# A change to a kernel

A Trainium2 kernel in raw Bass. Each change is traced through the code before it is run; then its result is given, and at the end why.

## The inputs

The reference program's inputs, by name, type and shape:

~~~text
x: float32 [2, 512, 128]
ctx_1024: float32 [2, 77, 128]
mask_BxS2_ik0: int32 [2, 77]
L0_xattn_Wq: float32 [128, 128]
L0_xattn_Wk: float32 [128, 128]
L0_xattn_Wv: float32 [128, 128]
L0_xattn_Wo: float32 [128, 128]
L0_ffn_ln1_w: float32 [128]
L0_ffn_ln1_b: float32 [128]
L0_ffn_q_w: float32 [128, 128]
L0_ffn_q_b: float32 [128]
L0_ffn_k_w: float32 [128, 128]
L0_ffn_k_b: float32 [128]
L0_ffn_v_w: float32 [128, 128]
L0_ffn_v_b: float32 [128]
L0_ffn_o_w: float32 [128, 128]
L0_ffn_o_b: float32 [128]
L0_ffn_ln2_w: float32 [128]
L0_ffn_ln2_b: float32 [128]
L0_ffn_router_w: float32 [128, 16]
L0_ffn_fc1_w: float32 [16, 128, 512]
L0_ffn_fc1_b: float32 [16, 512]
L0_ffn_fc2_w: float32 [16, 512, 128]
L0_ffn_fc2_b: float32 [16, 128]
L1_xattn_Wq: float32 [128, 512]
L1_xattn_Wk: float32 [128, 512]
L1_xattn_Wv: float32 [128, 512]
L1_xattn_Wo: float32 [512, 128]
L1_xattn_bo: float32 [128]
L1_ffn_Wqkv: float32 [384, 128]
L1_ffn_bqkv: float32 [384]
L1_ffn_Wo: float32 [128, 128]
L1_ffn_bo: float32 [128]
L1_ffn_g1: float32 [128]
L1_ffn_be1: float32 [128]
L1_ffn_g2: float32 [128]
L1_ffn_be2: float32 [128]
L1_ffn_Wg: float32 [8, 128]
L1_ffn_W1: float32 [8, 128, 512]
L1_ffn_b1: float32 [8, 512]
L1_ffn_W2: float32 [8, 512, 128]
L1_ffn_b2: float32 [8, 128]
L2_xattn_Wq: float32 [1024, 128]
L2_xattn_Wk: float32 [1024, 128]
L2_xattn_Wv: float32 [1024, 128]
L2_xattn_Wu: float32 [128, 1024]
L2_xattn_bu: float32 [128]
L2_xattn_qn_w: float32 [64]
L2_xattn_qn_b: float32 [64]
L2_xattn_kn_w: float32 [64]
L2_xattn_kn_b: float32 [64]
L2_ffn_norm1_w: float32 [128]
L2_ffn_norm2_w: float32 [128]
L2_ffn_wq: float32 [128, 128]
L2_ffn_wk: float32 [128, 128]
L2_ffn_wv: float32 [128, 128]
L2_ffn_wo: float32 [128, 128]
L2_ffn_router_w: float32 [128, 8]
L2_ffn_sh_gate: float32 [128, 256]
L2_ffn_sh_up: float32 [128, 256]
L2_ffn_sh_down: float32 [256, 128]
L2_ffn_e_gate: float32 [8, 128, 256]
L2_ffn_e_up: float32 [8, 128, 256]
L2_ffn_e_down: float32 [8, 256, 128]
L3_xattn_Wq: float32 [1024, 128]
L3_xattn_Wk: float32 [1024, 128]
L3_xattn_Wv: float32 [1024, 128]
L3_xattn_Wo: float32 [128, 1024]
L3_xattn_bo: float32 [128]
L3_ffn_gate_v: float32 [8, 128]
L3_ffn_gate_g: float32 [8]
L3_ffn_gate_b: float32 [8]
L3_ffn_w1_v: float32 [8, 512, 128]
L3_ffn_w1_g: float32 [8, 512]
L3_ffn_b1: float32 [8, 512]
L3_ffn_w2_v: float32 [8, 128, 512]
L3_ffn_w2_g: float32 [8, 128]
L3_ffn_b2: float32 [8, 128]
~~~

## The kernel

This version passes the check below. Parts that the changes do not touch are left out, as marked.

~~~python
from contextlib import ExitStack
import numpy as np
import concourse.bass as bass
from concourse import mybir
ALU = mybir.AluOpType
ACT = mybir.ActivationFunctionType
F32 = mybir.dt.float32
BF16 = mybir.dt.bfloat16
I32 = mybir.dt.int32
AX_X = mybir.AxisListType.X
P = 128
B = 2
S = 512
TB = S // P
NT = B * TB
KV = 77
BANK = 512
# ... lines 18 to 22 left out
HALF, CHUNKS = 8 * KV, 5
# ... lines 24 to 30 left out
MOE = [
    dict(E=16, C=4, act=ACT.Gelu, W=1028),
    dict(E=8, C=4, act=ACT.Relu, W=1028),
    dict(E=8, C=2, act=ACT.Silu, W=768),
    dict(E=8, C=4, act=ACT.Silu, W=1028),
]
# ... lines 37 to 42 stand in the diff
    p = np.arange(P)
    f = np.float32
    return {
        "ident": np.eye(P, dtype=f),
        "headmask": (p[:, None] // DS == np.arange(HS)).astype(f),
        "halfmask": (p[:, None] // 64 == np.arange(2)).astype(f),
        "later": np.triu(np.ones((P, P), f), 1) * f(-1e30),
        "before": np.triu(np.ones((P, P), f)),
        "firstness": np.broadcast_to(16.0 - np.arange(16, dtype=f), (P, 16)),
        "neghalf": np.full((P, 16), -0.5, f),
        "ones": np.ones((P, P), f),
# ... lines 54 to 59 stand in the diff
    row = lambda v: np.broadcast_to(v.reshape(1, -1), (P, v.size))
    blocks = dict(constants())
    blocks["ctxT"] = inp["ctx_1024"].transpose(2, 0, 1).reshape(P, B * KV)
    for l in range(4):
# ... lines 64 to 80 left out
        if l == 0:
# ... lines 82 to 87 left out
            blocks["m0_b2"] = inp[m + "fc2_b"]
        if l == 1:
            blocks["h_wqkv"] = inp[m + "Wqkv"].T
            blocks["h_wo"] = inp[m + "Wo"].T
# ... lines 92 to 97 stand in the diff
                blocks["s2_" + k[1] + "_w"] = inp[m + k]
            blocks["s2_norm1"], blocks["s2_norm2"] = col(inp[m + "norm1_w"]), col(inp[m + "norm2_w"])
            blocks["m2_router"] = inp[m + "router_w"]
        if l == 3:
# ... lines 102 to 108 left out
def expert_layout(inp):
    up = lambda w: w
    down = lambda w: w.reshape(w.shape[0], -1, P, P).transpose(0, 2, 1, 3).reshape(w.shape[0], P, -1)
    bias = lambda v: v.reshape(v.shape[0], 4, P).transpose(0, 2, 1)
# ... lines 113 to 120 left out
    out.append(np.concatenate([inp[m + "w1_v"].transpose(0, 2, 1), down(inp[m + "w2_v"].transpose(0, 2, 1)), bias(inp[m + "b1"])], 2))
    return out
def cuts(at):
    return [at[n][0] + at[n][2] for n in ("x0_wo", "m0_b2", "m1_b2", "m2_router", "m3_b2")]
# ... lines 125 to 131 stand in the diff
            return ctx.enter_context(nc.sbuf_tensor(name, shape, dt))
        def sem(name):
            return ctx.enter_context(nc.semaphore(name))
        def sems(names):
            return [sem(n) for n in names.split()]
        ends = cuts(at)
        held = sb("held", [P, ends[-1]])
        def w(name, lo=0, hi=None):
            a, r, c = at[name]
            return held[0:r, a + lo:a + (c if hi is None else hi)]
        x_res = sb("x_res", [P, NT * P])
        r_res = sb("r_res", [P, NT * P])
# ... lines 144 to 150 left out
        var = sb("var", [P, 4, 16])
        rstd = sb("rstd", [P, 4, 16])
        small = sb("small", [P, 4, 64])
        arena = sb("arena", [P, ARENA])
# ... lines 155 to 160 stand in the diff
        act_pad = sb("act_pad", [P, 4])
        psum = ctx.enter_context(nc.psum_tensor("psum", [P, 8 * BANK], F32))
        def bank(n, lo, hi, rows=P):
            return psum[0:rows, n * BANK + lo:n * BANK + hi]
# ... lines 165 to 173 left out
        X = take(dict(qT=8192, E=4 * CHUNKED, PT=3 * CHUNKED, sq=2048, xn=NT * P))
# ... lines 175 to 187 left out
        U = take(dict(P=16 * S, q=8 * S, k=8 * S, v0=TB * HS * 32, top=32, mp=48, rest=16, xn=S, lg=NT * 16, gap=32,
# ... lines 189 to 204 left out
        M = take(dict(h=2 * 2048, s=2048, w2n=1024, s2=8 * P, diag=8 * P, gv=P, gwT=8, ga=P, gb=P, gc=P,
                      m12=256, pre=256, tot=16, mk=256, gT=NT * P, gates=NT * 16))
        logits, xn_moe = U["lg"], values_out_all[:, 1280:1280 + NT * P]
        gates = M["gates"].rearrange("p (t e) -> p t e", t=NT)
# ... lines 209 to 212 left out
        D = take(dict(past_M=12032, w=2 * 1028, xin=4 * P, xe=2 * P, h=2 * 512, y=4 * P, back=16 * P, loc=256, slot=64))
        ranks, row_sums = D["xin"][:, 0:P], D["xin"][:, 2 * P:2 * P + 64]
        chosen = [D["back"][:, n * 1024:(n + 1) * 1024] for n in range(2)]
        W0 = [wexp[:, 0, :], wexp[:, 1, :], D["w"][:, 0:1028], D["w"][:, 1028:2056]]
# ... lines 217 to 224 left out
        a_ps, a_ok, w_ps, w_ok, vw_ps, vw_ok, pads_ok, bias_ok, ext_ok = sems(
            "a_ps a_ok w_ps w_ok vw_ps vw_ok pads_ok bias_ok ext_ok")
        sc_ps, e_sub, e_exp, e_inv, e_mul, pT_ps, pT_ok, y_ps, x_done = sems(
            "sc_ps e_sub e_exp e_inv e_mul pT_ps pT_ok y_ps x_done")
        a_stat, a_rstd, h0_ok, b_xn, s_xTp, s_xT, qkv_ps = sems(
            "a_stat a_rstd h0_ok b_xn s_xTp s_xT qkv_ps")
        ones_set, wide_set, pj_ps, hi_ok, v_in_ok = sems("ones_set wide_set pj_ps hi_ok v_in_ok")
        k_split, q_split, n_in = sems("k_split q_split n_in")
        part_out = [sem(f"part_out{n}") for n in range(B)]
        rep_in = [sem(f"rep_in{n}") for n in range(4)]
        top_in = [sem(f"top_in{n}") for n in range(2)]
        us_ps, us_ok, ut_ps, ut_ok, uo_ps, ov_ok, top_ok = sems("us_ps us_ok ut_ps ut_ok uo_ps ov_ok top_ok")
        t_ccT, t_ccS, t_y = sems("t_ccT t_ccS t_y")
        m_stat, m_rstd, m_xn, m_xTp, m_xT, lg_ps, lg_ok = sems("m_stat m_rstd m_xn m_xTp m_xT lg_ps lg_ok")
        g_sub, g_exp, g_m, g_loc, gate_ok, gT_ps, gT_ok, b2_ps, b2_ok = sems(
            "g_sub g_exp g_m g_loc gate_ok gT_ps gT_ok b2_ps b2_ok")
        w_in = [sem(f"w_in{n}") for n in range(2)]
        h_ps, h_ok, sg_ok, h2_ok, ye_ps, acc_ok, w2n_ok = sems("h_ps h_ok sg_ok h2_ok ye_ps acc_ok w2n_ok")
        n_sq, n_max, n_inv, n_pow, n_ok, n_gv, n_gvT, n_diag, n_row, n_s2 = sems(
            "n_sq n_max n_inv n_pow n_ok n_gv n_gvT n_diag n_row n_s2")
        w0_in = [sem(f"w0_in{n}") for n in range(4)]
        d_stored = [sem(f"d_stored{n}") for n in range(4)]
        d_back = [sem(f"d_back{n}") for n in range(4)]
# ... lines 248 to 253 stand in the diff
            return bass.ds(i * P + j * S, P)
        class Steps:
            def __init__(self, eng, semaphore):
                self.eng, self.sem, self.base, self.n, self.i, self.per = eng, semaphore, 0, 0, None, 0
# ... lines 258 to 261 left out
                self.base, self.n, self.i = self.base + trips * self.per, 0, None
            def then(self, instruction):
                self.n += 1
# ... lines 265 to 276 stand in the diff
        FIRST_HALF = [0, 16, 24, 40]
        FIRST_A, FIRST_W = [0, 4, 6, 6], [0, 4, 6, 10]
        KEYS_PS = [0, 1, 1, 2]
# ... lines 280 to 398 left out
        def load_count(l, e, side):
            before = 16 * (WB[l][side] + 1) - 8 * side
# ... lines 401 to 447 left out
        def _(sp):
# ... lines 449 to 481 left out
            def load_group(u, x):
# ... lines 483 to 485 left out
                for n in range(3):
                    rows = slice(24 * n, 24 * n + 24)
# ... lines 488 to 497 left out
            def selfattn(u):
                store_split(u, 0)
                sp.wait_ge(ones_set, u + 1)
# ... lines 501 to 515 left out
                                load(2, side, side)
            selfattn(0)
            sp.wait_ge(uo_ps, 4 * 2 * GROUPS)
            for side in range(2, 4):
# ... lines 520 to 532 stand in the diff
                    selfattn(1)
                else:
                    for side in range(2):
                        load(l, side, side)
                with sp.Fori(0, (n - 2) // 2) as i:
                    for side in range(2):
                        sp.wait_ge(ye_ps, i * 4 + (2 + KB[l] + 2 * side + 2))
                        load(l, i * 2 + (side + 2), side)
                if n % 2:
                    sp.wait_ge(ye_ps, 2 + KB[l] + 2 * (n - 2))
                    load(l, n - 1, 0)
            block_done(sp, 8)
            sp.dma_start(out.rearrange("(t p) d -> p t d", p=P),
                         x_res[:, :].rearrange("p (t d) -> p t d", d=P)).then_inc(stored, 16)
            sp.wait_ge(stored, 16)
        @block.gpsimd
        def _(pool):
# ... lines 550 to 644 left out
            def queues():
                pool.wait_ge(slots_ok, 1)
                for side in range(4):
                    pool.wait_ge(d_stored[side], 16 * (1 + E0 // 4))
                for g, n in returns():
                    pool.indirect_dma_start(
# ... lines 651 to 656 stand in the diff
                gv = small[0:8, 0, 33:34]
                step.then(pool.tensor_tensor(gv, gv, half[0:8, 0:1], ALU.pow))
                pool.tensor_tensor(gv, gv, w("m3_gate_g"), ALU.mult).then_inc(n_pow, 1)
            def row_norms3():
# ... lines 661 to 664 left out
            def experts3():
                pool.wait_ge(n_s2, 2)
                with pool.Fori(0, 4) as i:
                    for side in range(2):
                        pool.wait_ge(w_in[side], i * 16 + 16 * (WB[3][side] + 1))
# ... lines 670 to 675 left out
            for l in range(4):
# ... lines 677 to 680 left out
                    selfattn(l // 2)
                if l in (1, 3):
                    all_tokens(m_stat, MOE_AT[l] + 1, m_rstd)
                if l == 0:
# ... lines 685 to 690 stand in the diff
                elif l == 3:
                    router_norm3()
                    row_norms3()
                    experts3()
        @block.scalar
        def _(act):
            act.sem_inc(h_ok, 4)
            act.sem_inc(d_h, 2)
# ... lines 699 to 740 left out
            def xattn(l):
# ... lines 742 to 756 left out
                if l == 2:
                    def square(n):
# ... lines 759 to 880 left out
            def gating(l):
                E_ = MOE[l]["E"]
# ... lines 883 to 895 left out
            def turned_gates(l):
                E_ = MOE[l]["E"]
                act.wait_ge(gT_ps, [1, 2, 0, 3][l])
                act.activation(gatesT[0:E_, :], psum[0:E_, GB[l] * BANK:(GB[l] + 2) * BANK], ACT.Copy).then_inc(gT_ok, 1)
            def experts(l):
                m = MOE[l]
                n, func = m["E"], m["act"]
                def hidden(e, side, b):
                    if l == 2:
                        for c in range(2):
                            act.wait_ge(h_ps, e * 8 + (HPB[l] + 4 * b + c + 1))
                            act.wait_ge(h2_ok, e * 4 + (2 * b + c + 1))
                            act.activation(sg[:, b, c * BANK:(c + 1) * BANK], bank(c, 0, BANK), func).then_inc(sg_ok, 1)
                        return
                    for c in range(4):
                        act.wait_ge(h_ps, e * 8 + (HPB[l] + 4 * b + c + 1))
                        if c == 0:
                            act.wait_ge(ye_ps, e * 2 + (2 + KB[l] + b - 1))
                        kw = dict(bias=wexp[:, side, 1024 + c:1025 + c])
                        if l == 3:
                            if c == 0:
                                act.wait_ge(w2n_ok, e + 1)
                            kw["scale"] = s1_now[:, side, c:c + 1]
                        act.activation(hT[:, b, c * BANK:(c + 1) * BANK], bank(c, 0, BANK), func, **kw).then_inc(h_ok, 1)
                act.preload_act_table(func)
                hidden(0, 0, 0)
                hidden(0, 0, 1)
                if l == 2:
                    gating(l)
                    act.preload_act_table(func)
                hidden(1, 1, 0)
                if l != 2:
                    gating(l)
                hidden(1, 1, 1)
                with act.Fori(0, n // 2 - 1) as i:
                    for side in range(2):
                        for b in range(B):
                            hidden(i * 2 + (side + 2), side, b)
                if l == 2:
# ... lines 935 to 940 stand in the diff
                act.activation(M["gv"][0:8, :], w("m3_gate_v"), ACT.Square, accum_out=small[0:8, 0, 32:33]).then_inc(n_gv, 1)
                act.wait_ge(n_gvT, 1)
                act.activation(M["gwT"], bank(7, 0, 8), ACT.Copy).then_inc(n_gv, 1)
            def norm_rows3():
                for n in range(2):
                    act.wait_ge(n_row, n + 1)
                    act.activation(M["s2"][:, n * BANK:(n + 1) * BANK], bank(4 + n, 0, BANK), ACT.Copy).then_inc(n_s2, 1)
            def experts0():
                def activate(e, side, i):
                    act.wait_ge(d_H, e + 1)
                    act.wait_ge(w0_in[side], i * 16 + 16)
                    for c in range(4):
                        last = act.activation(D["h"][:, side % 2 * BANK + c * P:side % 2 * BANK + (c + 1) * P],
                                              bank(2 + side % 2, c * P, (c + 1) * P), ACT.Gelu,
                                              bias=W0[side][:, 1024 + c:1025 + c])
                    last.then_inc(d_h, 1)
# ... lines 957 to 965 left out
            for l in range(4):
# ... lines 967 to 969 left out
                elif l == 3:
                    norms3()
                    moe_input(l)
# ... lines 973 to 983 stand in the diff
            dve.sem_inc(h2_ok, 4)
            dve.sem_inc(acc_ok, 2)
            dve.sem_inc(d_xe, 2)
            dve.sem_inc(x_done, 2)
            dve.sem_inc(d_y, 2)
            for side in range(4):
                dve.sem_inc(d_stored[side], 16)
            def mask_term():
                dve.wait_ge(in_mask, 16)
                step.then(dve.tensor_copy(mask_f, mask_i[:, :, :].rearrange("p b n -> p (b n)")))
                mask = mask_f.rearrange("p (b n) -> p b n", b=B).unsqueeze(2).broadcast_to([P, B, 2, 4 * KV])
                dve.tensor_scalar(ext, mask, 1.0, MASKED, ALU.subtract, ALU.mult).then_inc(ext_ok, 1)
# ... lines 996 to 1027 left out
            def wide(v, n=TB):
                return v.unsqueeze(1).broadcast_to([P, n, P])
# ... lines 1030 to 1033 left out
            def centre_weights():
                held_in(dve, 3)
                for v in (by_head(w("x2_wq")), by_head(w("x2_wk"))):
                    step.then(dve.tensor_reduce(small[:, 1, 0:16], v, AX_X, ALU.add))
                    step.then(dve.tensor_scalar(small[:, 1, 16:32], small[:, 1, 0:16], 1.0 / 64, None, ALU.mult))
                    step.then(dve.tensor_tensor(v, v, small[:, 1, 16:32].unsqueeze(2).broadcast_to([P, 16, 64]),
                                                ALU.subtract))
                dve.memset(small[:, 1, 63:64], 0.0).then_inc(centred, 1)
# ... lines 1042 to 1212 left out
            def selfattn(u):
# ... lines 1214 to 1231 left out
                def projected(b):
                    r_, x_ = (v[:, b * S:(b + 1) * S] for v in (r_res, x_res))
# ... lines 1234 to 1243 left out
                def routed(b):
                    E_ = MOE[l]["E"]
# ... lines 1246 to 1273 left out
            def experts_input(l, src):
# ... lines 1275 to 1283 left out
                E_ = MOE[l]["E"]
# ... lines 1285 to 1297 left out
            def two_token():
# ... lines 1299 to 1332 left out
                for b in range(B):
                    r_ = r_res[:, b * S:(b + 1) * S]
# ... lines 1335 to 1339 left out
            def norms3():
# ... lines 1341 to 1343 left out
                dve.tensor_scalar(M["gv"][0:8, :], w("m3_gate_v"), small[0:8, 0, 33:34], None, ALU.mult).then_inc(n_pow, 1)
# ... lines 1345 to 1350 left out
            def top_mask(dst, src, n, shape):
                bc = lambda v: v.unsqueeze(2).broadcast_to(shape)
                best = small[:, 0, 0:NT] if n == 0 else small[:, 0, 8:16]
                first = small[:, 0, 16:24]
                step.then(dve.tensor_reduce(best, src, AX_X, ALU.max))
                step.then(dve.tensor_tensor(dst, src, bc(best), ALU.is_equal))
                step.then(dve.tensor_tensor(dst, dst, w("firstness", 0, shape[2]).unsqueeze(1).broadcast_to(shape), ALU.mult))
                step.then(dve.tensor_reduce(first, dst, AX_X, ALU.max))
                step.then(dve.tensor_tensor(dst, dst, bc(first), ALU.is_equal))
            def gating(l):
                E_ = MOE[l]["E"]
                shape = [P, NT, E_]
                n = NT * E_
                bc = lambda v: v.unsqueeze(2).broadcast_to(shape)
                t3 = lambda v: v[:, 0:n].rearrange("p (t e) -> p t e", e=E_)
# ... lines 1366 to 1377 stand in the diff
                    dve.tensor_tensor(G_, ga, gb, ALU.add).then_inc(gate_ok, 1)
                else:
                    m1, m2 = (M["m12"][:, k * n:k * n + n] for k in range(2))
                    top_mask(t3(m1), LG, 0, shape)
                    step.then(dve.scalar_tensor_tensor(M["gc"][:, 0:n], m1, FMIN, logits[:, 0:n], ALU.mult, ALU.add))
                    top_mask(t3(m2), gc, 1, shape)
                    dve.tensor_tensor(gc, LG, bc(small[:, 0, 0:NT]), ALU.subtract).then_inc(g_sub, 1)
# ... lines 1385 to 1388 left out
                if l == 0:
                    m12 = M["m12"].rearrange("p (k t e) -> p k t e", k=2, t=NT)
                    pre = M["pre"].rearrange("p (k t e) -> p k t e", k=2, t=NT)
# ... lines 1392 to 1394 left out
                    dve.tensor_tensor(M["tot"], pre[:, 0, NT - 1, :], m12[:, 0, NT - 1, :], ALU.add).then_inc(g_m, 1)
                    dve.wait_ge(g_loc, 1)
                    step.then(dve.scalar_tensor_tensor(M["mk"], bank(0, 0, 2 * n), float(CAPACITY), M["m12"], ALU.is_le, ALU.mult))
# ... lines 1398 to 1400 left out
                if l == 2:
                    step.then(dve.tensor_reduce(small[:, 0, 0:NT], gc, AX_X, ALU.max))
                    dve.tensor_tensor(gc, gc, bc(small[:, 0, 0:NT]), ALU.subtract).then_inc(g_sub, 1)
                    dve.wait_ge(g_exp, 3)
                    step.then(dve.tensor_tensor(M["ga"][:, 0:n], m1, m2, ALU.add))
                    step.then(dve.tensor_tensor(ga, ga, gc, ALU.mult))
                    step.then(dve.tensor_reduce(total, ga, AX_X, ALU.add))
                    step.then(dve.reciprocal(total, total))
                    step.then(dve.tensor_tensor(G_, ga, bc(total), ALU.mult))
# ... lines 1410 to 1415 stand in the diff
                dve.wait_ge(gate_ok, [1, 2, 0, 3][l])
                dve.tensor_tensor(acc[:, :], acc[:, :], psum[:, BB[l] * BANK:(BB[l] + 2) * BANK], ALU.add).then_inc(b2_ok, 1)
                dve.wait_ge(b2_ok, [1, 2, 0, 3][l])
            def gates0():
                E_ = E0
                n = NT * E_
                shape = [P, NT, E_]
                bc = lambda v: v.unsqueeze(2).broadcast_to(shape)
                ga = M["ga"][:, 0:n].rearrange("p (t e) -> p t e", e=E_)
                G_ = gates[:, :, 0:E_]
# ... lines 1426 to 1428 left out
                step.then(dve.tensor_tensor(q3(M["pre"]), q3(M["mk"]),
                                            w("queue").unsqueeze(1).broadcast_to([P, 2 * NT, E_]), ALU.mult))
                step.then(dve.tensor_tensor(M["pre"], M["pre"], D["loc"], ALU.add))
                step.then(dve.tensor_reduce(place, q3(M["pre"]), AX_X, ALU.add))
                dve.tensor_copy(slot_i[:, 0:16], place).then_inc(slots_ok, 1)
                step.then(dve.tensor_tensor(M["ga"], M["mk"][:, 0:n], M["mk"][:, n:2 * n], ALU.add))
                step.then(dve.tensor_tensor(M["ga"], M["ga"], M["gc"], ALU.mult))
# ... lines 1436 to 1439 left out
                dve.tensor_tensor(G_, ga, bc(total), ALU.mult).then_inc(gate_ok, 1)
                dve.wait_ge(gate_ok, 1)
                mk4 = M["mk"].rearrange("p (k t e) -> p k t e", k=2, t=NT)
                for k in range(2):
# ... lines 1444 to 1450 stand in the diff
                        return
                    for c in range(2):
                        dve.wait_ge(sg_ok, e * 4 + (2 + 2 * b + c + 1))
                        dve.wait_ge(h_ps, e * 8 + (HPB[l] + 4 * b + 2 + c + 1))
                        if c == 0:
                            dve.wait_ge(ye_ps, e * 2 + (2 + KB[l] + b - 1))
                        dve.tensor_tensor(hT[:, b, c * BANK:(c + 1) * BANK], sg[:, b, c * BANK:(c + 1) * BANK],
                                          bank(2 + c, 0, BANK), ALU.mult).then_inc(h2_ok, 1)
                def gather(e, side, b):
                    dve.wait_ge(ye_ps, e * 2 + (2 + KB[l] + b + 1))
                    dve.wait_ge(acc_ok, e * 2 + (2 + KB[l] + b - 1))
                    for t in range(TB):
                        a = acc[:, b * S + t * P:b * S + t * P + P]
                        last = dve.scalar_tensor_tensor(a, bank(4 + b, t * P, t * P + P),
                                                        gflat[:, bass.ds(e + (b * TB + t) * 16, 1)], a, ALU.mult, ALU.add)
                    last.then_inc(acc_ok, 1)
# ... lines 1467 to 1474 stand in the diff
                def features(e, side, i):
                    dve.wait_ge(d_T, e + 1)
                    dve.tensor_scalar(D["xe"][:, side % 2 * P:(side % 2 + 1) * P], bank(side % 2, 0, P),
                                      w("s0_ln2_w"), w("s0_ln2_b"), ALU.mult, ALU.add).then_inc(d_xe, 1)
                def answer(e, side, i):
                    dve.wait_ge(d_O, e + 1)
                    dve.wait_ge(d_stored[side], i * 16 + 16)
                    dve.tensor_copy(D["y"][:, side * P:(side + 1) * P], bank(4 + side % 2, 0, P)).then_inc(d_y, 1)
                def selected(e, side, i):
                    if not isinstance(e, int) or e > 1:
                        dve.wait_ge(d_T, e - 1)
# ... lines 1486 to 1507 left out
                        last = dve.scalar_tensor_tensor(a, D["back"][:, n * P:(n + 1) * P], D["slot"][:, 48 + n:49 + n], a,
                                                        ALU.mult, ALU.add)
# ... lines 1510 to 1514 left out
            def last_norm():
# ... lines 1516 to 1521 left out
                dve.tensor_tensor(x_res[:, :], x_res[:, :], r_res[:, :], ALU.add).then_inc(f_done, 1)
                dve.wait_ge(f_done, 1)
            for l in range(4):
                xattn(l)
                if l == 1:
                    two_token()
                elif l == 3:
                    moe_input(l)
# ... lines 1530 to 1540 stand in the diff
        def _(pe):
            pe.sem_inc(ye_ps, 2)
            ident = w("ident")
            mm, turn = pe.matmul, pe.transpose
            def prep(l):
                L = XATTN[l]
                G, NH, dh = L["G"], L["H"], L["dh"]
                wk, wv, wo, cT = (w(n) for n in (f"x{l}_wk", f"x{l}_wv", f"x{l}_wo", "ctxT"))
                keys, values, out_rows = prepared(l)
                held_in(pe, [0, 2, 3, 4][l])
# ... lines 1551 to 1556 stand in the diff
                    pe.wait_ge(centred, 1)
                    for b in range(B):
                        for n in range(2):
                            last = mm(bank(2 * b + n, 0, BANK, KV), cT[:, b * KV:(b + 1) * KV],
# ... lines 1561 to 1573 left out
                def slot(entry):
                    n = entry - (2 if l == 2 else 3)
                    if n >= 0:
                        kind, i = kinds[n], n % len(parts)
# ... lines 1578 to 1613 left out
            def xattn(l):
# ... lines 1615 to 1660 left out
                Q = qT_all.rearrange("p (b g t) -> p b g t", b=B, g=8)
                rows = halves_of(keys_of_tokens[:, 0:len(prep_parts(l)) * HALF], l)
                VW = halves_of(values_out_all[:, 0:len(prep_parts(l)) * CHUNKED], l, CHUNKED)
                def scores(n, at):
# ... lines 1665 to 1669 left out
                    for lo, hi, g in pieces(l == 2):
                        tokens = Q[:, b, 4 * half + g, i * P:(i + 1) * P] if l == 2 else xT_all[:, t * P:(t + 1) * P]
                        last = mm(psum[:, first + lo:first + hi], tokens, rows[:, b, half, lo:hi], start=True, stop=True)
                    if l == 0:
                        flat = ext[:, b].rearrange("p r n -> p (r n)")
                        for lo, hi, _ in pieces(False):
                            last = mm(psum[:, first + lo:first + hi], ident_bf[:, :], flat[:, lo:hi], start=False, stop=True,
                                      skip_group_check=True)
# ... lines 1678 to 1734 left out
            def selfattn(u):
# ... lines 1736 to 1759 left out
                def turned_scores(c, k):
# ... lines 1761 to 1767 left out
                    if u == 0:
                        last = mm(bank(first, lo, lo + P), later_bf[:, :], ident_bf[:, :], start=False, stop=True,
                                  skip_group_check=True)
# ... lines 1771 to 1792 left out
                def values(n):
# ... lines 1794 to 1801 left out
                    for j in range(4):
                        last = mm(psum[32 * j:32 * j + 32, 7 * BANK + lo:8 * BANK], v_wide[b][:, kt, 4 * g + j, :],
                                  p_self[:, n // 2 % 2, kt % 2, j, lo:S], start=(kt == 0), stop=(kt == TB - 1),
                                  skip_group_check=True)
# ... lines 1806 to 1818 left out
                    turn_tiles(t_bank("tokens", b), xn_moe, b, ut_ps)
                def router(b):
                    E_ = MOE[l]["E"]
# ... lines 1822 to 1875 left out
            def experts_input(l, src):
# ... lines 1877 to 1879 left out
                E_ = MOE[l]["E"]
# ... lines 1881 to 1903 left out
            def norms3():
                held_in(pe, 4)
                pe.wait_ge(n_pow, 2)
                turn(bank(7, 0, 8), M["gv"][0:8, :], ident[0:8, 0:8]).then_inc(n_gvT, 1)
# ... lines 1908 to 1913 left out
            def gating(l):
                E_ = MOE[l]["E"]
                if l == 0:
                    pe.wait_ge(g_m, 1)
                    mm(bank(0, 0, 256), w("before"), M["m12"], start=True, stop=True)
                    mm(bank(0, 0, 256), w("ones"), M["pre"], start=False, stop=True, skip_group_check=True)
                    mm(bank(0, P, 256), w("ones"), M["tot"].unsqueeze(1).broadcast_to([P, NT, E_]),
                       start=False, stop=True, skip_group_check=True).then_inc(g_loc, 1)
# ... lines 1922 to 1927 stand in the diff
                pe.wait_ge(gate_ok, n)
                for t in range(NT):
                    last = turn(psum[0:E_, GB[l] * BANK + t * P:GB[l] * BANK + (t + 1) * P], gates[:, t, 0:E_], ident)
                last.then_inc(gT_ps, 1)
            def biases(l):
                E_ = MOE[l]["E"]
                n = [1, 2, 0, 3][l]
                pe.wait_ge(gT_ok, n)
                for t in range(NT):
                    last = mm(psum[:, BB[l] * BANK + t * P:BB[l] * BANK + (t + 1) * P], gatesT[0:E_, t * P:(t + 1) * P],
                              w(f"m{l}_b2"), start=True, stop=True)
                last.then_inc(b2_ps, 1)
                if l == 0:
                    pe.wait_ge(b2_ok, n)
            def experts(l):
                m = MOE[l]
                C = m["C"]
                def hidden(e, side, b):
                    if b == 0:
                        pe.wait_ge(w_in[side], load_count(l, e, side))
                    for c in range(4):
                        if l != 2:
                            pe.wait_ge(h_ok, e * 8 + (HB[l] + 4 * b + c + 1))
                        elif c < 2:
                            pe.wait_ge(sg_ok, e * 4 + (2 * b + c + 1))
                        else:
                            pe.wait_ge(h2_ok, e * 4 + (2 * b + c - 2 + 3))
                        mm(bank(c, 0, BANK), wexp[:, side, c * P:(c + 1) * P], xT_all[:, b * S:(b + 1) * S],
                           start=True, stop=True).then_inc(h_ps, 1)
                def output(e, side, b):
                    if l == 2:
                        pe.wait_ge(h2_ok, e * 4 + (4 + 2 * b + 2))
                    else:
                        pe.wait_ge(h_ok, e * 8 + (4 + HB[l] + 4 * b + 4))
                    pe.wait_ge(acc_ok, e * 2 + (KB[l] + b + 1))
                    if l == 3:
                        pe.wait_ge(w2n_ok, e + 1)
                    for t in range(TB):
                        for c in range(C):
                            down = w2n[:, side, c * P:(c + 1) * P] if l == 3 else wexp[:, side, BANK + c * P:BANK + (c + 1) * P]
                            last = mm(bank(4 + b, t * P, (t + 1) * P), hT[:, b, c * BANK + t * P:c * BANK + (t + 1) * P], down,
                                      start=(c == 0), stop=(c == C - 1))
                    last.then_inc(ye_ps, 1)
                if l == 2:
                    pe.wait_ge(ut_ok, t_count(1, "tokens", B - 1))
                    pe.wait_ge(us_ok, s_count(1, "router", B - 1))
                else:
                    pe.wait_ge(m_xT, l + 1)
                    pe.wait_ge(lg_ok, l // 2 + 1)
                expert_order(pe, l, hidden, output, lambda late: gating(l) if late else None)
            def experts0():
# ... lines 1979 to 1985 left out
                def hidden(e, side, i):
                    pe.wait_ge(w0_in[side], i * 16 + 16)
                    pe.wait_ge(d_xe, e + 3)
                    pe.wait_ge(d_h, e + 1)
                    for c in range(4):
                        last = mm(bank(2 + side % 2, c * P, (c + 1) * P), W0[side][:, c * P:(c + 1) * P],
                                  D["xe"][:, side % 2 * P:(side % 2 + 1) * P], start=True, stop=True)
                    last.then_inc(d_H, 1)
                def output(e, side, i):
                    pe.wait_ge(d_h, e + 3)
                    pe.wait_ge(d_y, e + 1)
                    for c in range(4):
                        last = mm(bank(4 + side % 2, 0, P), D["h"][:, side % 2 * BANK + c * P:side % 2 * BANK + (c + 1) * P],
                                  W0[side][:, BANK + c * P:BANK + (c + 1) * P], start=(c == 0), stop=(c == 3))
                    last.then_inc(d_O, 1)
# ... lines 2001 to 2006 left out
            for l in range(4):
# ... lines 2008 to 2010 left out
                elif l == 3:
                    norms3()
                    moe_input(l)
# ... lines 2014 to 2024 stand in the diff
    inp = {k: np.asarray(v) for k, v in inputs.items()}
    blocks = layout(inp)
    at, first = {}, 0
    for name, block in blocks.items():
        at[name] = (first, block.shape[0], block.shape[1])
        first += block.shape[1]
    packed = np.zeros((P, first), np.float32)
    for name, block in blocks.items():
        a, rows, cols = at[name]
        packed[0:rows, a:a + cols] = block
    mask = np.ascontiguousarray(np.broadcast_to(np.tile(inp["mask_BxS2_ik0"], (1, 4)), (P, B, 4 * KV)))
    arrays = {"x": np.ascontiguousarray(inp["x"].reshape(B * S, P)), "mask": mask, "packed": packed}
# ... lines 2037 to 2049 stand in the diff
~~~

## The check

Each version is built for the chip and then run in the instruction-level simulator with its race detector on. The run must end, and the outputs must be finite and agree with the reference within bounds. A version can fail by a data race, a semaphore race, a deadlock, NaN or inf, wrong values, a read of memory that it has not written, or a refusal by the build. The simulator fills memory that was never written with NaN and refuses most reads of bytes that still belong to an earlier tile.

## Change 1, to the kernel above

~~~diff
--- before.py
+++ after.py
@@ -37,6 +37,7 @@
 CAPACITY = 2 * -(-B * S // 16)
 E0 = 16
 SLOTS = E0 * CAPACITY
+TILES1 = B * S // P + 8 - 1
 assert CAPACITY == P
 HS, DS = 16, 8
 def constants():
@@ -54,6 +55,15 @@
         "nought": np.zeros((P, CHUNKED - HALF), f),
         "places": np.broadcast_to(np.arange(1, P + 1, dtype=f), (P, P)),
         "queue": np.broadcast_to(np.arange(E0, dtype=f) * CAPACITY - 1, (P, E0)),
+    }
+def queue_constants():
+    e = np.arange(8)
+    wide = lambda v: np.broadcast_to(np.asarray(v, np.float32).reshape(1, -1), (P, np.size(v)))
+    return {
+        "r_steps": wide(P * e),
+        "r_ahead": wide(P * (e[None, :] < e[:, None])),
+        "r_within": wide(e[None, :] <= e[:, None]),
+        "r_tile": wide(np.arange(16)),
     }
 def layout(inp):
     col = lambda v: v.reshape(-1, 1)
@@ -92,6 +102,7 @@
             for k in ("bqkv", "bo", "g1", "be1", "g2", "be2"):
                 blocks["h_" + k] = row(inp[m + k])
             blocks["m1_router"] = inp[m + "Wg"].T
+            blocks.update(queue_constants())
             blocks["m1_b2"] = inp[m + "b2"]
         if l == 2:
             for k in ("wq", "wk", "wv", "wo"):
@@ -125,7 +136,7 @@
 def row_layout(inp):
     w1, w2 = inp["L3_ffn_w1_v"], inp["L3_ffn_w2_v"]
     return np.concatenate([w1.reshape(8, 4, P, P).transpose(0, 2, 1, 3).reshape(8, P, 4 * P), w2], 2)
-def program(nc, x, mask, packed, experts, rows, out, answers, parts_q, parts_k, at):
+def program(nc, x, mask, packed, experts, rows, zeros, out, answers, queued, parts_q, parts_k, at):
     ctx = ExitStack()
     with ctx:
         def sb(name, shape, dt=F32):
@@ -155,6 +166,7 @@
         pool_pad = sb("pool_pad", [P, 8])
         n_sum = sb("n_sum", [P, 40])
         slot_i = sb("slot_i", [P, 16], I32)
+        tile_e = sb("tile_e", [P, 16], I32)
         s1_now = sb("s1_now", [P, 2, 4])
         ident_bf = sb("ident_bf", [P, P], BF16)
         later_bf = sb("later_bf", [P, P], BF16)
@@ -248,6 +260,8 @@
         slots_ok, d_hot = sems("slots_ok d_hot")
         d_T, d_xe, d_H, d_h, d_O, d_y, d_done = sems("d_T d_xe d_H d_h d_O d_y d_done")
         f_stat, f_rstd, f_done = sems("f_stat f_rstd f_done")
+        cleared, tiles_ok, sent = sems("cleared tiles_ok sent")
+        q_in = [sem(f"q_in{n}") for n in range(4)]
         t1_e, t1_p, t1_av = sems("t1_e t1_p t1_av")
         block = ctx.enter_context(nc.Block())
         def tile(i, j):
@@ -265,12 +279,13 @@
                 instruction.then_inc(self.sem, 1)
                 at = self.base + self.n
                 self.eng.wait_ge(self.sem, at if self.i is None else self.i * self.per + at)
+        AFTER0, HELD0, STORED0, BACK0 = E0, 2 + E0, 16 * (1 + E0 // 4), 16 * 4
         GROUPS, TICKS, LEAD = 4 * B, 8 * 4 * B, 12
         ROWS = 72
-        KB = [2 * n for n in np.cumsum([0, 0, 8, 9, 8]).tolist()]
-        HB = [0, 0, 64, 64, 128]
+        KB = [2 * n for n in np.cumsum([0, 0, 0, 9, 8]).tolist()]
+        HB = [0, 0, 0, 0, 64]
         HPB = [4 * n for n in KB]
-        WB = [[0, 0], [0, 0], [4, 4], [9, 8]]
+        WB = [[0, 0], [0, 0], [0, 0], [5, 4]]
         GB, BB = [6, 6, 6, 6], [6, 6, 6, 6]
         XT = [2, 4, 2, 2]
         HALVES = [16, 8, 16, 16]
@@ -520,13 +535,36 @@
                 load0(side, side)
             for e in range(8):
                 sp.dma_start(rows3[:, e, :], rows[e]).then_inc(n_in, 16)
+            sp.dma_start(queued, zeros).then_inc(cleared, 16)
             with sp.Fori(0, E0 // 4 - 1) as i:
                 for k in range(4):
                     load_ahead(i * 4 + k, k)
                     store_answer(i * 4 + k, k)
             for k in range(4):
                 store_answer(E0 - 4 + k, k)
-            for l in range(1, 4):
+            def queues1():
+                def weights(j):
+                    e = sp.value_load(tile_e[0:1, j:j + 1], min_val=0, max_val=7)
+                    src = experts[1].rearrange("e p n -> p e n")[:, bass.ds(e, 1), :]
+                    sp.dma_start(W0[j % 4].unsqueeze(1), src).then_inc(w0_in[j % 4], 16)
+                def tokens(j):
+                    sp.dma_start(D["xin"][:, j % 4 * P:(j % 4 + 1) * P], queued[j * P:(j + 1) * P, :]).then_inc(q_in[j % 4], 16)
+                sp.wait_ge(tiles_ok, 1)
+                for j in range(4):
+                    weights(j)
+                sp.wait_ge(sent, 16 * NT)
+                for j in range(4):
+                    tokens(j)
+                for j in range(TILES1):
+                    if j + 4 < TILES1:
+                        sp.wait_ge(d_T, AFTER0 + j + 1)
+                        tokens(j + 4)
+                        sp.wait_ge(d_O, AFTER0 + j + 1)
+                        weights(j + 4)
+                    sp.wait_ge(d_y, HELD0 + j + 1)
+                    sp.dma_start(answers[j * P:(j + 1) * P, :], D["y"][:, j % 4 * P:(j % 4 + 1) * P]).then_inc(d_stored[j % 4], 16)
+            queues1()
+            for l in range(2, 4):
                 n = MOE[l]["E"] + (l == 2)
                 sp.wait_ge(ye_ps, 2 + KB[l])
                 if l == 2:
@@ -651,6 +689,18 @@
                         D["back"][:, n * P:(n + 1) * P], None, answers,
                         bass.IndirectOffsetOnAxis(ap=slot_i[:, n:n + 1], axis=0))\
                         .then_inc(d_back[g], 16)
+            def queues1():
+                pool.wait_ge(cleared, 16)
+                pool.wait_ge(m_xn, 2 + B)
+                pool.wait_ge(slots_ok, 2)
+                for t in range(NT):
+                    pool.indirect_dma_start(queued, bass.IndirectOffsetOnAxis(ap=slot_i[:, t:t + 1], axis=0),
+                                            r_res[:, t * P:(t + 1) * P], None).then_inc(sent, 16)
+                for side in range(4):
+                    pool.wait_ge(d_stored[side], STORED0 + 16 * len(range(side, TILES1, 4)))
+                for t in range(NT):
+                    pool.indirect_dma_start(D["back"][:, t * P:(t + 1) * P], None, answers,
+                                            bass.IndirectOffsetOnAxis(ap=slot_i[:, t:t + 1], axis=0)).then_inc(d_back[t // TB], 16)
             def router_norm3():
                 held_in(pool, 4)
                 pool.wait_ge(n_max, 2)
@@ -685,6 +735,7 @@
                     queues()
                 elif l == 1:
                     inverse_norms()
+                    queues1()
                     all_tokens(f_stat, 1, f_rstd)
                     for b in range(B):
                         rsqrt(rstd[0:KV, 1 + b, :], var[0:KV, 1 + b, :], kvar_ok, b + 1, krstd_ok)
@@ -935,6 +986,17 @@
                     for b in range(B):
                         hidden(n, 0, b)
                 act.preload_act_table(ACT.Exp)
+            def experts1():
+                turned_gates(1)
+                for j in range(TILES1):
+                    act.wait_ge(w0_in[j % 4], 16 * (E0 // 4 + j // 4 + 1))
+                    if j >= 2:
+                        act.wait_ge(d_O, AFTER0 + j - 1)
+                    for c in range(4):
+                        act.wait_ge(d_H, AFTER0 + 4 * j + c + 1)
+                        act.activation(D["h"][:, j % 2 * BANK + c * P:j % 2 * BANK + (c + 1) * P],
+                                       bank(2 + j % 2, c * P, (c + 1) * P), ACT.Relu,
+                                       bias=W0[j % 4][:, 1024 + c:1025 + c]).then_inc(d_h, 1)
             def norms3():
                 held_in(act, 4)
                 block_done(act, 7)
@@ -973,11 +1035,13 @@
                     norm_rows3()
                 else:
                     selfattn(l // 2)
-                if l:
-                    experts(l)
-                else:
+                if l == 0:
                     gating(l)
                     experts0()
+                elif l == 1:
+                    experts1()
+                else:
+                    experts(l)
         @block.vector
         def _(dve):
             step = Steps(dve, dve_step)
@@ -1366,12 +1430,8 @@
                 LG, ga, gb, gc = t3(logits), t3(M["ga"]), t3(M["gb"]), t3(M["gc"])
                 G_ = gates[:, :, 0:E_]
                 total = small[:, 0, 24:32]
-                if l in (1, 3):
-                    dve.wait_ge(lg_ok, l // 2 + 1)
-                if l == 1:
-                    top_mask(ga, LG, 0, shape)
-                    dve.tensor_copy(G_, ga).then_inc(gate_ok, 1)
-                elif l == 3:
+                if l == 3:
+                    dve.wait_ge(lg_ok, 2)
                     top_mask(ga, LG, 0, shape)
                     step.then(dve.scalar_tensor_tensor(M["gc"][:, 0:n], M["ga"][:, 0:n], FMIN, logits[:, 0:n], ALU.mult, ALU.add))
                     top_mask(gb, gc, 1, shape)
@@ -1410,6 +1470,65 @@
                     step.then(dve.memset(gates[:, :, E_:E_ + 1], 1.0))
                 if l != 2:
                     add_biases(l)
+            def places1():
+                n, E_ = NT * 8, 8
+                shape = [P, NT, E_]
+                t3 = lambda v: v[:, 0:n].rearrange("p (t e) -> p t e", e=E_)
+                e8 = lambda v: v.rearrange("p (e k) -> p e k", k=8)
+                square = [P, 8, 8]
+                m, pre, ga = t3(M["m12"]), t3(M["pre"]), t3(M["ga"])
+                tiles_of, start = small[:, 0, 32:40], small[:, 0, 40:48]
+                ended = small[:, 1, 32:40]
+                dve.wait_ge(lg_ok, 1)
+                top_mask(m, t3(logits), 0, shape)
+                step.then(dve.memset(pre[:, 0, :], 0.0))
+                for t in range(1, NT):
+                    step.then(dve.tensor_tensor(pre[:, t, :], pre[:, t - 1, :], m[:, t - 1, :], ALU.add))
+                dve.tensor_tensor(M["tot"][:, 0:E_], pre[:, NT - 1, :], m[:, NT - 1, :], ALU.add).then_inc(g_m, 1)
+                dve.tensor_copy(gates[:, :, 0:E_], m).then_inc(gate_ok, 1)
+                dve.wait_ge(g_loc, 2)
+                step.then(dve.tensor_tensor(e8(M["mk"][:, 0:64]), bank(0, n, n + 8).unsqueeze(2).broadcast_to(square),
+                                            w("r_steps").unsqueeze(1).broadcast_to(square), ALU.is_gt))
+                step.then(dve.tensor_reduce(tiles_of, e8(M["mk"][:, 0:64]), AX_X, ALU.add))
+                each = tiles_of.unsqueeze(1).broadcast_to(square)
+                step.then(dve.tensor_tensor(e8(M["mk"][:, 64:128]), e8(w("r_ahead")), each, ALU.mult))
+                step.then(dve.tensor_reduce(start, e8(M["mk"][:, 64:128]), AX_X, ALU.add))
+                step.then(dve.tensor_tensor(ga, t3(bank(0, 0, n)), start.unsqueeze(1).broadcast_to(shape), ALU.add))
+                step.then(dve.tensor_tensor(ga, ga, m, ALU.mult))
+                step.then(dve.tensor_reduce(small[:, 0, 48:56], ga, AX_X, ALU.add))
+                dve.tensor_scalar(slot_i[:, 0:NT], small[:, 0, 48:56], 1.0, None, ALU.subtract).then_inc(slots_ok, 1)
+                step.then(dve.tensor_tensor(e8(M["mk"][:, 128:192]), e8(w("r_within")), each, ALU.mult))
+                step.then(dve.tensor_reduce(ended, e8(M["mk"][:, 128:192]), AX_X, ALU.add))
+                past = M["pre"][:, P:2 * P].rearrange("p (j e) -> p j e", e=8)
+                step.then(dve.tensor_tensor(past, ended.unsqueeze(1).broadcast_to([P, 16, 8]),
+                                            w("r_tile").unsqueeze(2).broadcast_to([P, 16, 8]), ALU.is_le))
+                step.then(dve.tensor_reduce(small[:, 1, 40:56], past, AX_X, ALU.add))
+                dve.tensor_scalar(tile_e[:, 0:16], small[:, 1, 40:56], 7.0, None, ALU.min).then_inc(tiles_ok, 1)
+            def experts1():
+                def features(j):
+                    dve.wait_ge(d_T, AFTER0 + j + 1)
+                    if j >= 2:
+                        dve.wait_ge(d_H, AFTER0 + 4 * (j - 1))
+                    dve.tensor_copy(D["xe"][:, j % 2 * P:(j % 2 + 1) * P], bank(j % 2, 0, P)).then_inc(d_xe, 1)
+                def answer(j):
+                    dve.wait_ge(d_O, AFTER0 + j + 1)
+                    if j >= 4:
+                        dve.wait_ge(d_stored[j % 4], STORED0 + 16 * (j // 4))
+                    dve.tensor_copy(D["y"][:, j % 4 * P:(j % 4 + 1) * P], bank(4 + j % 2, 0, P)).then_inc(d_y, 1)
+                places1()
+                centre_weights()
+                dve.wait_ge(sent, 16 * NT)
+                add_biases(1)
+                features(0)
+                features(1)
+                for j in range(TILES1):
+                    if j + 2 < TILES1:
+                        features(j + 2)
+                    answer(j)
+                for b in range(B):
+                    r_ = r_res[:, b * S:(b + 1) * S]
+                    dve.wait_ge(d_back[b], BACK0 + 16 * TB)
+                    step.then(dve.tensor_tensor(r_, r_, D["back"][:, b * S:(b + 1) * S], ALU.add))
             def add_biases(l):
                 acc = r_res if l == 1 else x_res
                 dve.wait_ge(b2_ps, [1, 2, 0, 3][l])
@@ -1444,7 +1563,7 @@
                     step.then(dve.tensor_tensor(mk4[:, k], mk4[:, k], G_, ALU.mult))
                 step.then(dve.tensor_reduce(D["slot"][:, 48:64], q3(M["mk"]), AX_X, ALU.add))
             def experts(l):
-                acc = r_res if l == 1 else x_res
+                acc = x_res
                 gflat = M["gates"]
                 def product(e, side, b):
                     if l != 2:
@@ -1467,8 +1586,6 @@
                 def gates_ready(late):
                     if not late:
                         gating(l)
-                        if l == 1:
-                            centre_weights()
                 expert_order(dve, l, product, gather, gates_ready)
                 dve.wait_ge(acc_ok, 2 + KB[l + 1])
             def experts0():
@@ -1530,11 +1647,13 @@
                     norm_rows3()
                 else:
                     selfattn(l // 2)
-                if l:
-                    experts(l)
-                else:
+                if l == 0:
                     gating(l)
                     experts0()
+                elif l == 1:
+                    experts1()
+                else:
+                    experts(l)
                 if l == 1:
                     last_norm()
         @block.tensor
@@ -1551,6 +1670,9 @@
                 if l == 1:
                     pe.wait_ge(d_h, 2 + E0)
                     pe.wait_ge(d_y, 2 + E0)
+                elif l == 2:
+                    pe.wait_ge(d_y, HELD0 + TILES1)
+                    pe.wait_ge(b2_ok, 2)
                 elif l:
                     pe.wait_ge(acc_ok, 2 + KB[l])
                 if l == 2:
@@ -1922,6 +2044,47 @@
                 elif l != 2:
                     turned_gates(l)
                     biases(l)
+            def places1():
+                n = NT * 8
+                pe.wait_ge(g_m, 2)
+                mm(bank(0, n, n + 8), w("ones"), M["tot"][:, 0:8], start=True, stop=True)
+                mm(bank(0, 0, n), w("before"), M["m12"][:, 0:n], start=True, stop=True)
+                mm(bank(0, 0, n), w("ones"), M["pre"][:, 0:n], start=False, stop=True, skip_group_check=True).then_inc(g_loc, 1)
+            def experts1():
+                def turned(j):
+                    pe.wait_ge(q_in[j % 4], 16 * (j // 4 + 1))
+                    if j >= 2:
+                        pe.wait_ge(d_xe, HELD0 + j - 1)
+                    turn(bank(j % 2, 0, P), D["xin"][:, j % 4 * P:(j % 4 + 1) * P], ident).then_inc(d_T, 1)
+                def hidden(j):
+                    pe.wait_ge(w0_in[j % 4], 16 * (E0 // 4 + j // 4 + 1))
+                    pe.wait_ge(d_xe, HELD0 + j + 1)
+                    if j >= 2:
+                        pe.wait_ge(d_h, HELD0 + 4 * (j - 1))
+                    for c in range(4):
+                        mm(bank(2 + j % 2, c * P, (c + 1) * P), W0[j % 4][:, c * P:(c + 1) * P],
+                           D["xe"][:, j % 2 * P:(j % 2 + 1) * P], start=True, stop=True).then_inc(d_H, 1)
+                def output(j):
+                    if j >= 2:
+                        pe.wait_ge(d_y, HELD0 + j - 1)
+                    for c in range(4):
+                        pe.wait_ge(d_h, HELD0 + 4 * j + c + 1)
+                        last = mm(bank(4 + j % 2, 0, P), D["h"][:, j % 2 * BANK + c * P:j % 2 * BANK + (c + 1) * P],
+                                  W0[j % 4][:, BANK + c * P:BANK + (c + 1) * P], start=(c == 0), stop=(c == 3))
+                    last.then_inc(d_O, 1)
+                places1()
+                turned_gates(1)
+                biases(1)
+                pe.wait_ge(slots_ok, 2)
+                turned(0)
+                turned(1)
+                hidden(0)
+                for j in range(TILES1):
+                    if j + 2 < TILES1:
+                        turned(j + 2)
+                    if j + 1 < TILES1:
+                        hidden(j + 1)
+                    output(j)
             def turned_gates(l):
                 E_ = MOE[l]["E"]
                 n = [1, 2, 0, 3][l]
@@ -2014,11 +2177,13 @@
                     norm_rows3()
                 else:
                     selfattn(l // 2)
-                if l:
-                    experts(l)
-                else:
+                if l == 0:
                     gating(l)
                     experts0()
+                elif l == 1:
+                    experts1()
+                else:
+                    experts(l)
 def kernel(**inputs):
     import concourse.bacc as bacc
     from concourse.bass_utils import run_bass_kernel_spmd
@@ -2037,13 +2202,15 @@
     for l, e in enumerate(expert_layout(inp)):
         arrays[f"experts{l}"] = np.ascontiguousarray(e)
     arrays["rows"] = np.ascontiguousarray(row_layout(inp))
+    arrays["zeros"] = np.zeros((TILES1 * P, P), np.float32)
     nc = bacc.Bacc("TRN2", target_bir_lowering=False, num_devices=1)
     ap = {n: nc.dram_tensor(n, a.shape, mybir.dt.from_np(a.dtype), kind="ExternalInput").ap() for n, a in arrays.items()}
     out = nc.dram_tensor("out", (B * S, P), F32, kind="ExternalOutput").ap()
     answers = nc.dram_tensor("answers", (SLOTS, P), F32, kind="Internal").ap()
+    queued = nc.dram_tensor("queued", (TILES1 * P, P), F32, kind="Internal").ap()
     parts_q = nc.dram_tensor("parts_q", (2, B, 3 * P, S), BF16, kind="Internal").ap()
     parts_k = nc.dram_tensor("parts_k", (2, B, 3, 3 * P, S), BF16, kind="Internal").ap()
-    program(nc, ap["x"], ap["mask"], ap["packed"], [ap[f"experts{l}"] for l in range(4)], ap["rows"], out, answers,
-            parts_q, parts_k, at)
+    program(nc, ap["x"], ap["mask"], ap["packed"], [ap[f"experts{l}"] for l in range(4)], ap["rows"], ap["zeros"], out, answers,
+            queued, parts_q, parts_k, at)
     r = run_bass_kernel_spmd(nc, [arrays], core_ids=[0])
     return r.results[0]["out"].reshape(B, S, P)
~~~

### Trace

1. The diff, hunk by hunk.
 - `TILES1` = 8+8-1 = 15. `queue_constants` adds 8+64+64+16 = 152 columns, placed before `m1_b2`.
 - New `zeros` input, DRAM `queued` (15*128 rows), SBUF `tile_e`, and semaphores `cleared tiles_ok sent` plus `q_in[4]`.
 - `AFTER0`=16, `HELD0`=18, `STORED0`=80, `BACK0`=64. `KB`, `HB` and `WB` lose layer 1.
 - SP: zeroes `queued`; `queues1` loads weights into `W0` and tokens into `D["xin"]`, and stores `D["y"]`.
 - Pool: `queues1` scatters `r_res` and gathers `D["back"]`.
 - ACT: `experts1` reads banks 2/3 and writes `D["h"]`.
 - DVE: `places1` reads bank 0 and writes `slot_i` and `tile_e`; `experts1` reads banks 0/1, 4/5 and 6/7.
 - PE: new wait before `prep(2)`, then `places1` and `experts1` on banks 0-7.
 - Layer 1 dispatch is changed on ACT, DVE and PE.

2. Do the rebased counters fit? `KB` = 2*[0,0,0,9,17] = [0,0,0,18,34]. `HPB[3]` = 72, which is layer 2's 9 experts times 8 `h_ps`. `HB[3]` = 0, because layer 2 does not increment `h_ok` and layer 1 no longer does. `WB[3]` = [5,4]: nine loads over two sides. Layer 3's `lg_ok` stays 2. These close.

3. Do the bases of the reused counters hold? `d_xe`, `d_h` and `d_y` start at 2 and gain 16, giving `HELD0` = 18. `d_T`, `d_H` and `d_O` gain 16 with no visible seed. `d_stored` starts at 16 and gains 64, giving 80. Each `w0_in` gains 4*16, so tile 0 waits for 80. `g_m`, `g_loc` and `slots_ok` reach 1 in layer 0 and 2 here. `gate_ok`, `gT_ok` and `b2_ok` keep 2 for l=1. All agree.

4. Is the placement arithmetic right? `w("before")` counts tokens at or before p in a tile, and `w("ones")` times `pre` adds earlier tiles, so the rank starts at 1. `r_steps` compares the count with 0,128,...,896, giving ceil(count/128), at most 8. `r_ahead[e,k]` = 128 for k<e, giving the start row. Subtracting 1 gives a row from 0. `ended` counts tiles through e; `past` summed gives the expert of tile j, and `min 7` bounds unused tiles. The tile sum is at most 15. The `start=True` on columns 0:64 of bank 0 clears bits but not the earlier data in 64:72. Correct values.

5. Are the constants and scratch safe? The `r_*` columns lie in the `m1_b2` cut, index 2. DVE's wait for that cut falls in left-out lines if anywhere, so it is not judged. `small[:,1,32:56]` misses `centre_weights`' 0:32 and 63. `past` uses `pre` columns 128:256 while PE reads 0:64. `slot_i` was last read by layer 0's returns, and `d_back` is the returns' completion count. Operands are legal: at most one PSUM input per DVE instruction, and none on Pool.

6. Does `queued` have an order? SP's zeroing increments `cleared`; Pool waits 16 before scattering. The eight scatters go to distinct rows, since each token has its own slot. SP waits `sent` at 16*8 = 128, the whole total, before reading. `add_biases(1)` changes `r_res` only after the same wait. Whether `m_xn` = 4 marks the finished `r_res` lies in left-out lines. `answers` is 2048 rows, above 1920.

7. Run tile slots. j=0: SP waits `d_T` 17, issues `tokens(4)`, waits `d_O` 17, issues `weights(4)`, waits `d_y` 19 and stores. j=4: `answer(4)` waits `d_stored[0]` 96, the store of tile 0. j=10: `tokens(14)` waits `d_T` 27, so `turned(10)` has read xin slot 2. j=14: no refill, and its store ends `d_stored[2]` at 80+64 = 144; side 3 ends at 128. Pool waits for exactly these values. One DMA is in flight per semaphore of `q_in`, `w0_in` or `d_stored`, so the Trainium skill's warning on two DMAs sharing one count does not apply to them.

8. Could this loop deadlock? PE issues `turned(0)`, `turned(1)`, `hidden(0)`; then `turned(2)`, `hidden(1)`, `output(0)`. `turned(2)` needs `d_xe` 19, from `features(0)`. `features(2)` needs `d_H` 20, from `hidden(0)`. `answer(0)` needs `output(0)`. At PE trip 3, `turned(5)` needs `tokens(5)`, which SP issues after storing tile 0. No cycle. On the final trip, `output(14)` needs `answer(12)`, which precedes it. Pool's final waits block only its later work; `inverse_norms` is left out.

9. Do old readers of the space finish? `sp.wait_ge(ye_ps, 2 + KB[2])` is now met by the seed 2, so what protects `wexp` from layer 2 loads? SP has already waited `d_y` 33, after the last `d_O` and all bias reads. `prep(2)` waits `d_y` 33 and `b2_ok` 2, closing banks 0-7. `turned(0)` overwrites bank 0 only after `slots_ok` 2, past DVE's last read of it.

10. What of PSUM banks 2 and 3 inside one tile? PE `hidden(j)` writes `bank(2 + j % 2, c * P, (c + 1) * P)` for c=0..3, now with `.then_inc(d_H, 1)` on every chunk. ACT waits `d_H, AFTER0 + 4 * j + c + 1` and reads the same chunk. For j=0, the c=0 matmul raises `d_H` to 17. ACT may then read bank 2 columns 0:128. PE goes directly to c=1, columns 128:256 of bank 2, with no wait on ACT.
 The next `d_h` gate on this bank is in `hidden(2)`, two tiles later. The bytes differ, but bank and partitions are the same. Could anything else separate them? Before the chunk loop PE waits only `w0_in`, `d_xe` and the older `d_h`; inside it there is no wait. The Trainium skill's PSUM page says a TensorE write and a ScalarE access of the same bank and quadrant at once raise `PSUM_COLLISION` even at disjoint columns, and that guarding must be by bank.

11. Is the same pattern absent from layer 0? There `last.then_inc(d_H, 1)` fires once, after all four chunks, and `hidden` waits `d_h, e + 1` before rewriting, so ACT and PE never share a bank. The older `experts` on ACT also releases per chunk, but chunk c has its own `bank(c, 0, BANK)`. The new code joins per-chunk release to one bank for four chunks. The suspicion stands.

12. Other bank pairs. `output(j)` increments `d_O` only after its fourth matmul and reuses bank 4/5 after `d_y`. `turned` reuses bank 0/1 after `d_xe`. Banks 6/7 pass PE, ACT, PE, DVE through `gT_ps`, `gT_ok` and `b2_ps`. These are clean.

13. Forecast. Counts, slots and queue order hold where printed. The ranked fault is the unordered pair in step 10: PE chunks 1-3 of a tile against ACT's read of an earlier chunk in the same PSUM bank, first at tile 0 of layer 1. No semaphore orders them on any schedule, though a clash in time depends on ACT starting before PE finishes the chunks. The expected first failure is a PSUM bank conflict. What keeps a pass possible is that the columns are disjoint, so a check by bytes alone would see no overlap.

Verdict before the run: it fails with a data race (chance of passing: 30 in 100).

### Result

The version failed with a data race.

~~~text
PsumBankConflict: PSUM bank conflict (core 0): Activation READ(psum) and the earlier PE WRITE(psum) both use PSUM bank 2, partitions 0-31, and nothing orders them: the earlier instruction is PE instruction #1522 and engine Activation is only synchronized with PE instructions through #1519.
Prior Instruction I-7647 :  PE Matmult out=[dt.float32@psum_set+1408:[[4096, 128], [1, 128]]] in=[dt.float32@arena_set+14600:[[23680, 128], [1, 128]], dt.float32@wexp_set+384:[[2056, 128], [1, 128]]] start_tensor_calc=True stop_tensor_calc=True tile_size=(128, 128) tile_position=(0, 0)  update:S[d_H]++1
Current Instruction I-2055 : ACT Activation wait:S[d_H]>=17 out=[dt.float32@arena_set+14856:[[23680, 128], [1, 128]]] in=[dt.float32@psum_set+1024:[[4096, 128], [1, 128]], dt.float32@wexp_set+1024:[[2056, 128], [1, 1]], 1, 0] func=ActivationFunctionType.Relu  update:S[d_h]++1
~~~

## Trying a fix

Step 10 found this fault. Activation with wait d_H>=17 reads psum columns 1024 to 1151 for tile 0. PE #1522 writes columns 1408 to 1535, chunk 3 of the same bank 2, while Activation is synchronized only through #1519. A repair must make tile completion, `d_H` 20, precede the first read.

~~~diff
--- before.py
+++ after.py
@@ -993,6 +993,6 @@
                     if j >= 2:
                         act.wait_ge(d_O, AFTER0 + j - 1)
+                    act.wait_ge(d_H, AFTER0 + 4 * j + 4)
                     for c in range(4):
-                        act.wait_ge(d_H, AFTER0 + 4 * j + c + 1)
                         act.activation(D["h"][:, j % 2 * BANK + c * P:j % 2 * BANK + (c + 1) * P],
                                        bank(2 + j % 2, c * P, (c + 1) * P), ACT.Relu,
~~~

ACT now starts reading a bank after all four matmuls of its tile, while PE may fill only the other bank; `hidden(j + 2)` already waits for all four `d_h` increments of tile j. Counter totals and space stay unchanged. No wait cycle arises, because PE issues all four chunks without waiting inside that loop. The remaining risk is a fault hidden behind the first, in later tiles or in the handover to layer 2, where several lines are left out. Chance of passing: 77 in 100.

The patched version passed the check.

The pass confirms that waiting for all four `d_H` increments of a tile closes the reported pair and that no second fault shows in the simulator, though the patched version was not run on a chip. The patch cures the fault with no more order than one shared bank needs. It gives up the overlap of ACT's early chunks with PE's later chunks of the same tile, while the per-chunk `d_h` release to `output` stays. Two phrases of the try are too strong. A repair need not put `d_H` 20 before the first read: PE could instead wait for ACT's read before each later chunk, or the chunks could have separate banks. And "only the other bank" holds for banks 2 and 3 alone, since PE may also write banks 0, 1, 4 and 5 while ACT reads.

## Why change 1 failed

The Trainium skill's PSUM page gives the deciding rule: accesses by two engines must be ordered by bank and quadrant, not by address. Before the change, layer 1 ran the older `experts`, where chunk c had its own `bank(c, 0, BANK)`, so a signal per chunk covered the whole bank.

A chip is exposed too: the page reports `PSUM_COLLISION` and mostly wrong read data when such accesses overlap, even at disjoint columns.

The trace in hindsight. The forecast was right, and step 10 decided it. Step 11 has one false phrase, "so ACT and PE never share a bank": in layer 0 both use `bank(2 + side % 2, ...)`, and the single `last.then_inc(d_H, 1)` and `d_h` keep them from using it at the same time. The counts recompute: 18, 80, 96, 27, 144, 128, 33. Step 13's doubt, whether disjoint columns might pass, is settled. Steps 5, 6 and 8 leave left-out lines open: the `m1_b2` cut wait, `m_xn` and `inverse_norms`; the patched version passed with all three as they were.

To carry over. When a change splits one completion signal into a signal per chunk, check whether the chunks share a PSUM bank and quadrant; if they do, each read must be ordered against every write there, whatever the columns: the reader can wait for the last write, or a later write can wait for the read.
